# A change to a kernel

A Trainium2 kernel in raw Bass. Each change is traced through the code before it is run; then its result is given, and at the end why.

## The inputs

From the reference program:

~~~python
kernel_name = 'mk_conv_attn_hybrid_d2_conv_nchw128_622d8a'
~~~

The reference program's inputs, by name, type and shape:

~~~text
x: float32 [32, 128, 28, 28]
L0_conv_w_shift1: float32 [128, 128, 3, 3]
L0_conv_w_add1: float32 [128, 128, 3, 3]
L0_conv_bn1_gamma: float32 [128]
L0_conv_bn1_beta: float32 [128]
L0_conv_w_shift2: float32 [128, 128, 3, 3]
L0_conv_w_add2: float32 [128, 128, 3, 3]
L0_conv_bn2_gamma: float32 [128]
L0_conv_bn2_beta: float32 [128]
L1_attn_W: float32 [384, 128]
L1_attn_b: float32 [384]
L1_ffn_router_w: float32 [128, 8]
L1_ffn_router_b: float32 [8]
L1_ffn_expert_w: float32 [8, 128, 128]
L1_ffn_expert_b: float32 [8, 128]
~~~

## The kernel

This version passes the check below. Parts that the changes do not touch are left out, as marked.

~~~python
import numpy as np
import concourse.bass as bass
from concourse import mybir
from contextlib import ExitStack
F32 = mybir.dt.float32
U32 = mybir.dt.uint32
ALU = mybir.AluOpType
ACT = mybir.ActivationFunctionType
AX = mybir.AxisListType
C = 128
H = W = 28
HP, WP = H + 2, W + 2
# ... lines 13 to 23 left out
PER_GROUP = C // GROUPS
JS = 2
STEPS = PER_GROUP // JS
ACT_TAPS = 4
ACT_SLOTS, DVE_SLOTS = 5, 6
TILES = (
# ... lines 30 to 37 left out
def plan():
# ... lines 39 to 41 left out
    first, last = [len(TILES[0])] * JS, [0] * JS
    for q in range(len(TILES[0])):
        quad = []
        for g in range(GROUPS):
# ... lines 46 to 56 left out
            first[p], last[p] = min(first[p], q), max(last[p], q)
# ... lines 58 to 62 left out
    return quads, act, dve, first, last
# ... lines 64 to 75 left out
    before = []
# ... lines 77 to 86 left out
def adder_layer(nc, name, chunks, load_chunk, norm, w_shift, w_add, store, stats_out):
    ctx = ExitStack()
    with ctx:
        def sb(n, shape, dt=F32):
            return ctx.enter_context(nc.sbuf_tensor(f"{name}_{n}", shape, dt))
        def sem(n):
            return ctx.enter_context(nc.semaphore(f"{name}_{n}"))
# ... lines 94 to 112 left out
        psum = ctx.enter_context(nc.psum_tensor(f"{name}_psum", [C, 8, 512], F32))
        dist = psum[:, 0:BANKS, 0:BANK_PIX]
        piece_ps = psum[:, BANKS, 0:PIECE_PIX]
# ... lines 116 to 149 left out
        def over_chunks(eng, body):
            if chunks > 2:
                with eng.Fori(0, chunks // 2 - 1) as i:
# ... lines 153 to 156 left out
        def over_steps(eng, first, last, step):
            with eng.Fori(first, last) as jj:
# ... lines 159 to 161 left out
        def _(sp):
            sp.dma_start(wraw, w_shift).then_inc(weights_in, 16)
            sp.dma_start(wadd[:].rearrange("p g j t -> p (g j t)"), w_add).then_inc(weights_in, 16)
            sp.sem_inc(stored, 16 * store.dmas)
# ... lines 166 to 169 left out
            def chunk_io(c, parity, last_pair):
# ... lines 171 to 174 left out
                sp.sem_inc(passed, 1)
# ... lines 176 to 180 left out
        def _(pool):
# ... lines 182 to 192 left out
            def normalise(c):
                if norm is None:
                    return
                scale, shift = norm
                x = inner(xin)
                pool.wait_ge(input_in, 16 * LOADS * (c + 1))
                pool.sem_inc(passed, 1)
                pool.tensor_scalar(x, x, scale, shift, ALU.mult, ALU.add).then_inc(normed, 1)
                pool.wait_ge(normed, c * NORM_STEPS + 1)
                pool.sem_inc(passed, 1)
                pool.tensor_scalar(x, x, 0.0, None, ALU.max).then_inc(normed, 1)
            def stage(c, jj):
                for p in range(JS):
                    pool.wait_ge(quads_done, (c * STEPS + jj) * QUADS + LAST_QUAD[p] + 1)
                    pool.sem_inc(passed, 1)
# ... lines 208 to 213 left out
            def chunk_help(c, parity, more):
# ... lines 215 to 221 left out
                src = window(y[parity], ACT_TAPS)
                for n in range(BOX_STEPS):
                    if n:
                        pool.wait_ge(boxed, c * BOX_STEPS + n)
                        src = rows_of(box[:, :])
                    pool.tensor_tensor(rows_of(box[:, :]), src, window(y[parity], ACT_TAPS + 1 + n), ALU.add)\
# ... lines 228 to 231 left out
        def _(dve):
            dve.sem_inc(dve_kept, N_DVE_BANKS)
            dve.sem_inc(counted, BANKS)
# ... lines 235 to 242 left out
            link(dve.scalar_tensor_tensor(wbit, wpow, float(np.sqrt(np.float32(2))), wmag, ALU.mult, ALU.is_lt))
            link(dve.scalar_tensor_tensor(wpow, wbit, 1.0, wpow, ALU.add, ALU.mult))
            link(dve.scalar_tensor_tensor(wpow, wmag, THRESHOLD, wpow, ALU.is_ge, ALU.mult))
# ... lines 246 to 248 left out
            link(dve.tensor_tensor(wflat, wraw, wpow, ALU.add))
            link(dve.tensor_reduce(wsum_taps[:, :], wadd[:, :, :, ACT_TAPS:TAPS].rearrange("p g j t -> p (g j) t"),
                                   axis=AX.X, op=ALU.add))
            dve.wait_ge(wsum_done, 1)
            link(dve.tensor_copy(wsum[:, :], psum[:, BANKS, 0:1]))
# ... lines 254 to 258 left out
            def body(c, parity, more, jj):
                u = c * STEPS + jj
                sums = 0
                for t, (q, p, g, taps) in enumerate(DVE_PLAN):
# ... lines 263 to 268 left out
                    for tap in taps[1:]:
# ... lines 270 to 272 left out
                        ins = dve.scalar_tensor_tensor(tile, window(y[parity], tap), w_now[:, p, g, tap:tap + 1], tile,
                                                       ALU.max, ALU.add)
# ... lines 275 to 279 left out
            def chunk_work(c, parity, more):
                dve.wait_ge(piece_kept, BANKS + c * STEPS)
                dve.sem_inc(passed, 1)
                over_steps(dve, 0, STEPS, lambda jj: body(c, parity, more, jj))
                for b in range(1, BANKS, 2):
                    dve.wait_ge(sums_done, c * BANKS + b + 1)
                    dve.tensor_scalar(box[:, b * BANK_PIX:(b + 1) * BANK_PIX], dist[:, b, :], wsum[:, 0:1], None, ALU.add)\
# ... lines 287 to 296 left out
        def _(act):
            def body(c, parity, jj):
                u = c * STEPS + jj
                for t, (q, p, g, (tap,)) in enumerate(ACT_PLAN):
# ... lines 301 to 303 left out
                    act.activation(rows_of(act_ring[:, ACT_SLOT[t], :]), window(y[parity], tap), ACT.Abs,
                                   bias=w_now[:, p, g, tap:tap + 1], scale=-1.0).then_inc(act_tiles, 1)
            def chunk_work(c, parity, more):
                act.wait_ge(piece_kept, BANKS + c * STEPS)
                act.sem_inc(passed, 1)
                over_steps(act, 0, STEPS, lambda jj: body(c, parity, jj))
                for b in range(0, BANKS, 2):
                    act.wait_ge(sums_done, c * BANKS + b + 1)
                    act.activation(box[:, b * BANK_PIX:(b + 1) * BANK_PIX], dist[:, b, :], ACT.Identity,
                                   bias=wsum[:, 0:1], scale=1.0).then_inc(act_kept, 1)
            act.sem_inc(act_kept, N_ACT_BANKS)
# ... lines 315 to 318 left out
        def _(pe):
            pe.sem_inc(quads_done, QUADS)
            pe.wait_ge(cleared, 8)
            pe.wait_ge(wstep, 10)
            pe.matmul(psum[:, BANKS, 0:1], wsum_taps[:, :], ones[:, 0:1], start=True, stop=True).then_inc(wsum_done, 1)
            pe.wait_ge(wstep, 11)
            def piece(ps, row0, rows):
                for tap in range(TAPS):
                    last = pe.matmul(rows_of(ps), wq[:, tap, :], window(xin, tap, row0, rows),
                                     start=(tap == 0), stop=(tap == TAPS - 1))
                last.then_inc(piece_done, 1)
            def input_ready(c):
                if norm is None:
# ... lines 332 to 337 left out
            def body(c, parity, more, jj):
                u = c * STEPS + jj
                for q, quad in enumerate(QUAD_PLAN):
# ... lines 341 to 349 left out
                    for b in range(BANKS):
                        for g, (t, is_act, p) in enumerate(quad):
                            tile = act_ring[:, ACT_SLOT[t], :] if is_act else dve_ring[:, DVE_SLOT[t], :]
                            last = pe.matmul(dist[PER_GROUP * g:PER_GROUP * (g + 1), b, :],
# ... lines 354 to 356 left out
                    last.then_inc(quads_done, 1)
# ... lines 358 to 370 left out
                              stop=True, skip_group_check=True).then_inc(sums_done, 1)
            over_chunks(pe, chunk_work)
TOK = H * W
TT = 112
NT = TOK // TT
# ... lines 376 to 381 stand in the diff
DEN_EPS = 1e-6
def batch_norm_scale(nc, name, stats, gamma, beta, scale, shift):
    with (
        nc.sbuf_tensor(f"{name}_mv", [C, 2], F32) as mv,
        nc.sbuf_tensor(f"{name}_gb", [C, 2], F32) as gb,
        nc.sbuf_tensor(f"{name}_half", [C, 1], F32) as half,
        nc.sbuf_tensor(f"{name}_rstd", [C, 1], F32) as rstd,
        nc.semaphore(f"{name}_params_in") as params_in,
        nc.semaphore(f"{name}_mv_ready") as mv_ready,
        nc.semaphore(f"{name}_half_ready") as half_ready,
        nc.semaphore(f"{name}_rstd_ready") as rstd_ready,
        nc.semaphore(f"{name}_scaled") as scaled,
        nc.Block() as block,
    ):
# ... lines 396 to 400 left out
        def _(pool):
            pool.memset(half[:], -0.5).then_inc(half_ready, 1)
            pool.wait_ge(half_ready, 1)
            pool.wait_ge(mv_ready, 2)
            pool.tensor_tensor(rstd[:], mv[:, 1:2], half[:], ALU.pow).then_inc(rstd_ready, 1)
        @block.vector
        def _(dve):
            dve.bn_aggr(mv[:], stats[:].rearrange("p n s -> p (n s)")).then_inc(mv_ready, 1)
            dve.wait_ge(mv_ready, 1)
            dve.tensor_scalar(mv[:, 1:2], mv[:, 1:2], BN_EPS, None, ALU.add).then_inc(mv_ready, 1)
            dve.wait_ge(rstd_ready, 1)
            dve.wait_ge(params_in, 32)
            dve.tensor_tensor(scale, gb[:, 0:1], rstd[:], ALU.mult).then_inc(scaled, 1)
            dve.wait_ge(scaled, 1)
            dve.tensor_tensor(shift, mv[:, 0:1], scale, ALU.mult).then_inc(scaled, 1)
            dve.wait_ge(scaled, 2)
            dve.tensor_tensor(shift, gb[:, 1:2], shift, ALU.subtract).then_inc(scaled, 1)
def token_layer(nc, images, conv_image, x_image, scale, shift, wqkv, b_qkv, b_v, router_w, router_b,
                expert_w, expert_b, out_image):
    ctx = ExitStack()
    with ctx:
        def sb(n, shape, dt=F32):
            return ctx.enter_context(nc.sbuf_tensor(f"t_{n}", shape, dt))
        def sem(n):
            return ctx.enter_context(nc.semaphore(f"t_{n}"))
        ident = sb("ident", [C, C])
        causal = sb("causal", [TT, TT])
        minus_half = sb("minus_half", [TT, NT])
        rank = sb("rank", [TT, E])
# ... lines 430 to 435 stand in the diff
        w_expert = sb("w_expert", [C, E * C])
        bias_expert = sb("bias_expert", [NT * E, NT * C])
        conv_in = sb("conv_in", [C, TOK])
        x_in = sb("x_in", [C, TOK])
        pre = sb("pre", [C, TOK])
# ... lines 441 to 447 left out
        norm_a_ch = sb("norm_a_ch", [C, TOK])
        low = [sb(f"low_{s}", [C, TOK]) for s in "qk"]
# ... lines 450 to 452 left out
        v_tok = sb("v_tok", [TT, NT, V1])
# ... lines 454 to 457 left out
        t2 = sb("t2", [TT, NT, C])
# ... lines 459 to 463 left out
        norm_b_ch = sb("norm_b_ch", [C, TOK])
        prob = sb("prob", [TT, NT, E])
        work = sb("work", [TT, NT, E])
        mask1 = sb("mask1", [TT, NT, E])
        mask2 = sb("mask2", [TT, NT, E])
# ... lines 469 to 474 stand in the diff
        def by_channels(bank):
            return [(slice(0, SPLIT), psum[:, bank, 0:SPLIT]), (slice(SPLIT, TOK), psum[:, bank + 1, 0:TOK - SPLIT])]
        def ch_tile(bank, t):
            return psum[:, bank + t // PER_BANK, (t % PER_BANK) * TT:(t % PER_BANK + 1) * TT]
        def by_tokens(bank):
            return psum[0:TT, bank:bank + 2, :].rearrange("p b (t c) -> p (b t) c", c=C)[:, 0:NT, :]
        def tok_tile(bank, t):
            return psum[0:TT, bank + t // PER_BANK, (t % PER_BANK) * C:(t % PER_BANK + 1) * C]
        def score_tile(t):
            return psum[0:TT, t // PER_BANK, (t % PER_BANK) * TT:(t % PER_BANK + 1) * TT]
        def state_tile(t):
            return psum[:, 2 + t // O_BANK, (t % O_BANK) * V1:(t % O_BANK + 1) * V1]
        def o_tile(t):
            return psum[0:TT, t // O_BANK, (t % O_BANK) * V1:(t % O_BANK + 1) * V1]
        def cols(t):
            return slice(t * TT, (t + 1) * TT)
        T01, B23, EXPERTS, B67 = 0, 2, 4, 6
        logits_ps = psum[0:TT, B67, 0:NT * E].rearrange("p (t e) -> p t e", e=E)
        gate_ps = psum[0:NT * E, B67 + 1, 0:TT]
        consts_in = sem("consts_in")
        const_made = sem("const_made")
        const_sum = sem("const_sum")
        loaded = sem("loaded")
        pre_ready = sem("pre_ready")
# ... lines 499 to 507 left out
        qk_ps = sem("qk_ps")
        low_ready = sem("low_ready")
        exp_ready = sem("exp_ready")
        qk_ready = sem("qk_ready")
        v_ps = sem("v_ps")
        v_ready = sem("v_ready")
# ... lines 514 to 524 left out
        rstd_b_ready = sem("rstd_b_ready")
        norm_b_ready = sem("norm_b_ready")
        norm_b_ps = sem("norm_b_ps")
        norm_b_ch_ready = sem("norm_b_ch_ready")
        logits_made = sem("logits_made")
        gate_step = sem("gate_step")
# ... lines 531 to 550 stand in the diff
            def load(n):
                sp.dma_start(conv_in[:, :], conv_image(n)).then_inc(loaded, 16)
                sp.dma_start(x_in[:, :], x_image(n)).then_inc(loaded, 16)
            def keep(n):
                sp.wait_ge(out_ch_ready, n + 2)
                sp.dma_start(out_image(n), out_ch[:, :]).then_inc(out_stored, 16)
            sp.sem_inc(out_stored, 16)
            load(0)
            sp.dma_start(w_qkv[:].rearrange("p s c -> p (s c)"), wqkv).then_inc(consts_in, 16)
            sp.dma_start(bias_qk[:, :], b_qkv).then_inc(consts_in, 16)
            sp.dma_start(bias_v[:, :], b_v).then_inc(consts_in, 16)
            sp.dma_start(w_router[:, :], router_w).then_inc(consts_in, 16)
            sp.dma_start(bias_router[:, :], router_b).then_inc(consts_in, 16)
            sp.dma_start(w_expert[:, :], expert_w).then_inc(consts_in, 16)
            sp.wait_ge(const_made, 8)
            for t in range(NT):
# ... lines 567 to 577 stand in the diff
        CONSTS = 16 * (6 + NT)
        @block.gpsimd
        def _(pool):
            pool.memset(ident[:], 0.0).then_inc(const_made, 1)
            pool.memset(causal[:], 1.0).then_inc(const_made, 1)
            pool.memset(minus_half[:], -0.5).then_inc(const_made, 1)
            pool.memset(bias_expert[:], 0.0).then_inc(const_made, 1)
            pool.memset(v_tok[:, :, C:V1], 1.0).then_inc(const_made, 1)
            pool.memset(rank[:], 1.0).then_inc(const_made, 1)
            pool.wait_ge(const_made, 6)
            pool.affine_select(out=ident[:], in_=ident[:], compare_op=ALU.not_equal, fill=1.0, base=0,
# ... lines 589 to 591 left out
            for e in range(E - 1):
                pool.memset(rank[:, e:e + 1], float(E - e)).then_inc(const_made, 1)
            def rstd(n, stat, mv, var, var_made, out, ready):
                pool.wait_ge(stat, 2 * NT * (n + 1))
                pool.sem_inc(passed, 1)
                pool.tensor_scalar(var[:], mv[:, :, 1], LN_EPS, None, ALU.add).then_inc(var_made, 1)
                pool.wait_ge(var_made, n + 1)
                pool.tensor_tensor(out[:], var[:], minus_half[:], ALU.pow).then_inc(ready, 1)
            def rstd_of_a(n):
# ... lines 601 to 610 stand in the diff
                dve.wait_ge(loaded, 32 * (n + 1))
                dve.scalar_tensor_tensor(pre[:, :], conv_in[:, :], scale, x_in[:, :], ALU.mult, ALU.add)\
                    .then_inc(pre_ready, 1)
            def stats(n, src, st, mv, stat):
                for t in range(NT):
                    dve.bn_stats(st[:, t, :], src[:, t, :]).then_inc(stat, 1)
                for t in range(NT):
                    if t == 0:
                        dve.wait_ge(stat, 2 * NT * n + NT)
                        dve.sem_inc(passed, 1)
                    dve.bn_aggr(mv[:, t, :], st[:, t, :]).then_inc(stat, 1)
            def normalise(src, mv, rstd, out, ready):
                for t in range(NT):
                    last = dve.tensor_scalar(out[:, t, :], src[:, t, :], mv[:, t, 0:1], rstd[:, t:t + 1],
                                             ALU.subtract, ALU.mult)
                last.then_inc(ready, 1)
            def a_stats(n):
                dve.wait_ge(t_tok_ready, n + 1)
                stats(n, t_tok, st_a, mv_a, stat_a)
# ... lines 630 to 641 stand in the diff
                    for at, ps in by_channels(bank):
                        last = dve.scalar_tensor_tensor(qk[s][:, at], ps, bias_qk1[:, s:s + 1], low[s][:, at],
                                                        ALU.add, ALU.max)
# ... lines 645 to 651 stand in the diff
                dve.wait_ge(score_ps, n + 1)
                mask = causal[:, :].rearrange("p (o c) -> p o c", o=1)
                for t, k in ((0, PER_BANK), (PER_BANK, NT - PER_BANK)):
                    last = dve.tensor_tensor(score[:, t:t + k, :],
                                             psum[0:TT, t // PER_BANK, 0:k * TT].rearrange("p (t c) -> p t c", c=TT),
                                             mask.broadcast_to((TT, k, TT)), ALU.mult)
                last.then_inc(score_ready, 1)
            def a_state(n):
                dve.wait_ge(state_ps, n + 1)
                dve.tensor_copy(state[:, 1, :], state_tile(0)).then_inc(state_step, 1)
                for t in range(2, NT):
                    dve.wait_ge(state_step, (NT - 1) * n + t - 1)
                    dve.tensor_tensor(state[:, t, :], state_tile(t - 1), state[:, t - 1, :], ALU.add)\
                        .then_inc(state_step, 1)
            def a_out(n):
                dve.wait_ge(o_ps, n + 1)
                full = psum[0:TT, 0:2, 0:O_BANK * V1].rearrange("p b (t c) -> p b t c", c=V1)[:, :, :, C:V1]
                dve.tensor_scalar(den[:, 0:6].rearrange("p (b t o) -> p b t o", b=2, o=1), full, DEN_EPS, None, ALU.add)\
                    .then_inc(den_step, 1)
                dve.tensor_scalar(den[:, 6:7], o_tile(6)[:, C:V1], DEN_EPS, None, ALU.add).then_inc(den_step, 1)
                dve.wait_ge(den_step, 3 * n + 2)
                dve.reciprocal(rden[:, :], den[:, 0:NT]).then_inc(den_step, 1)
                dve.wait_ge(den_step, 3 * n + 3)
                for t in range(NT):
                    last = dve.scalar_tensor_tensor(t2[:, t, :], o_tile(t)[:, 0:C], rden[:, t:t + 1], t_tok[:, t, :],
                                                    ALU.mult, ALU.add)
                last.then_inc(t2_ready, 1)
            def b_stats(n):
                dve.wait_ge(t2_ready, n + 1)
                stats(n, t2, st_b, mv_b, stat_b)
            def b_norm(n):
                dve.wait_ge(rstd_b_ready, n + 1)
                normalise(t2, mv_b, rstd_b, norm_b, norm_b_ready)
            def b_router(n):
                at = [0]
                def step(ins):
                    at[0] += 1
                    ins.then_inc(gate_step, 1)
                    dve.wait_ge(gate_step, GATE_STEPS * n + at[0])
                def per_expert(x):
                    return x.rearrange("p (t o) -> p t o", o=1).broadcast_to((TT, NT, E))
                ranks = rank[:, :].rearrange("p (o e) -> p o e", o=1).broadcast_to((TT, NT, E))
                biases = bias_router[:, :].rearrange("p (o e) -> p o e", o=1).broadcast_to((TT, NT, E))
                some, first, second, total = (top[:, i, :] for i in range(4))
                def highest(out, x):
                    step(dve.tensor_reduce(out, x[:, :, :], axis=AX.X, op=ALU.max))
                dve.wait_ge(logits_made, n + 1)
                step(dve.tensor_tensor(prob[:, :, :], logits_ps, biases, ALU.add))
                highest(some, prob)
                step(dve.tensor_tensor(prob[:, :, :], prob[:, :, :], per_expert(some), ALU.subtract))
                dve.wait_ge(prob_exp, n + 1)
                step(dve.tensor_reduce(total, prob[:, :, :], axis=AX.X, op=ALU.add))
                step(dve.reciprocal(total, total))
                step(dve.tensor_tensor(prob[:, :, :], prob[:, :, :], per_expert(total), ALU.mult))
                for value, mask in ((first, mask1), (second, mask2)):
                    highest(value, prob)
                    step(dve.tensor_tensor(work[:, :, :], prob[:, :, :], per_expert(value), ALU.is_equal))
                    step(dve.tensor_tensor(work[:, :, :], work[:, :, :], ranks, ALU.mult))
                    highest(some, work)
                    step(dve.tensor_tensor(mask[:, :, :], work[:, :, :], per_expert(some), ALU.is_equal))
                    if mask is mask1:
                        step(dve.scalar_tensor_tensor(prob[:, :, :], mask[:, :, :], -2.0, prob[:, :, :], ALU.mult, ALU.add))
                step(dve.tensor_tensor(total, first, second, ALU.add))
                step(dve.reciprocal(total, total))
                step(dve.tensor_tensor(first, first, total, ALU.mult))
                step(dve.tensor_tensor(second, second, total, ALU.mult))
                step(dve.tensor_tensor(gate[:, :, :], mask1[:, :, :], per_expert(first), ALU.mult))
                step(dve.tensor_tensor(work[:, :, :], mask2[:, :, :], per_expert(second), ALU.mult))
# ... lines 720 to 777 stand in the diff
                act.wait_ge(pre_ready, n + 1)
                act.activation(t_ch[:, :], pre[:, :], ACT.Relu, bias=shift, scale=1.0).then_inc(t_ch_ready, 1)
            def a_t_tok(n):
                act.wait_ge(t_ps, n + 1)
                act.copy(t_tok[:, :, :], by_tokens(T01)).then_inc(t_tok_ready, 1)
            def keep_channels(out, bank, made, at_least, ready):
                act.wait_ge(made, at_least)
                for at, ps in by_channels(bank):
                    last = act.copy(out[:, at], ps)
                last.then_inc(ready, 1)
# ... lines 788 to 796 stand in the diff
            def b_norm(n):
                keep_channels(norm_b_ch, B67, norm_b_ps, n + 1, norm_b_ch_ready)
            def b_prob(n):
                act.wait_ge(gate_step, GATE_STEPS * n + 3)
                act.activation(prob[:, :, :], prob[:, :, :], ACT.Exp).then_inc(prob_exp, 1)
# ... lines 802 to 834 stand in the diff
                pe.wait_ge(ready, at_least)
                for t in range(NT):
                    last = pe.transpose(ch_tile(bank, t), src[:, t, :], ident[0:TT, 0:TT])
                last.then_inc(made, 1)
            def to_tokens(src, bank, made):
                for t in range(NT):
                    last = pe.transpose(tok_tile(bank, t), src[:, cols(t)], ident[:, :])
                last.then_inc(made, 1)
            def a_t(n):
                pe.wait_ge(t_ch_ready, n + 1)
                if not isinstance(n, int) or n > 0:
                    pe.wait_ge(t2_ready, n)
                to_tokens(t_ch, T01, t_ps)
            def a_norm(n):
                to_channels(norm_a, B23, norm_a_ready, n + 1, norm_a_ps)
            def a_qk(n):
                pe.wait_ge(norm_a_ch_ready, n + 1)
                for s, bank in ((0, T01), (1, B23)):
                    for at, ps in by_channels(bank):
# ... lines 854 to 871 stand in the diff
            def a_out(n):
                pe.wait_ge(score_ready, n + 1)
                pe.wait_ge(state_step, (NT - 1) * (n + 1))
                for t in range(NT):
                    last = pe.matmul(o_tile(t), score[:, t, :], v_tok[:, t, :], start=True, stop=(t == 0))
                    if t:
                        last = pe.matmul(o_tile(t), q_ch[:, cols(t)], state[:, t, :], start=False, stop=True)
                last.then_inc(o_ps, 1)
            def b_norm(n):
                pe.wait_ge(out_ch_ready, n + 1)
                to_channels(norm_b, B67, norm_b_ready, n + 1, norm_b_ps)
            def b_router(n):
                pe.wait_ge(norm_b_ch_ready, n + 1)
                for t in range(NT):
                    last = pe.matmul(logits_ps[:, t, :], norm_b_ch[:, cols(t)], w_router[:, :], start=True, stop=True)
                last.then_inc(logits_made, 1)
            def b_gates(n):
# ... lines 889 to 940 stand in the diff
        self.x = x
    def __call__(self, sp, xin, chunk, done):
        view = xin[:].rearrange("p (h n) w -> p h n w", n=IMGS)
        for n in range(IMGS):
            sp.dma_start(view[:, 1:1 + H, n, 1:1 + W],
# ... lines 946 to 968 left out
def build(nc, x, w_shift1, w_add1, gamma1, beta1, w_shift2, w_add2, gamma2, beta2, wqkv, b_qkv, b_v, router_w,
          router_b, expert_w, expert_b, out):
    images = x.shape[0]
    chunks = images // IMGS
    kept1 = nc.dram_tensor("kept1", (chunks, C, PIX), F32).ap()
    kept2 = nc.dram_tensor("kept2", (images, C, TOK), F32).ap()
    def image_of(t):
        return lambda n: t[bass.ds(n, 1)].rearrange("o c x -> (o c) x")
    with (
        nc.sbuf_tensor("stats1", [C, chunks * BANKS, 6], F32) as stats1,
        nc.sbuf_tensor("stats2", [C, chunks * BANKS, 6], F32) as stats2,
        nc.sbuf_tensor("bn1", [C, 2], F32) as bn1,
        nc.sbuf_tensor("bn2", [C, 2], F32) as bn2,
    ):
# ... lines 983 to 987 left out
        token_layer(nc, images, image_of(kept2), image_of(x.rearrange("n c h w -> n c (h w)")), bn2[:, 0:1],
                    bn2[:, 1:2], wqkv, b_qkv, b_v.broadcast_to((TT, C)), router_w, router_b.broadcast_to((TT, E)),
                    expert_w, expert_b, image_of(out.rearrange("n c h w -> n c (h w)")))
def kernel(x, L0_conv_w_shift1, L0_conv_w_add1, L0_conv_bn1_gamma, L0_conv_bn1_beta, L0_conv_w_shift2,
# ... lines 992 to 1001 left out
    arrays = {
# ... lines 1003 to 1009 left out
        "router_w": L1_ffn_router_w, "router_b": np.asarray(L1_ffn_router_b).reshape(1, E),
        "expert_w": np.asarray(L1_ffn_expert_w).transpose(1, 0, 2).reshape(C, E * C), "expert_b": L1_ffn_expert_b,
# ... lines 1012 to 1018 left out
~~~

## The check

Each version is built for the chip and then run in the instruction-level simulator with its race detector on. The run must end, and the outputs must be finite and agree with the reference within bounds. A version can fail by a data race, a semaphore race, a deadlock, NaN or inf, wrong values, a read of memory that it has not written, or a refusal by the build. The simulator fills memory that was never written with NaN and refuses most reads of bytes that still belong to an earlier tile.

## Change 1, to the kernel above

~~~diff
--- before.py
+++ after.py
@@ -376,6 +376,9 @@
 PER_BANK = 4
 SPLIT = PER_BANK * TT
 E = 8
+ACT_E = 3
+DVE_E = E - ACT_E
+DVE_AT = (PER_BANK - ACT_E, DVE_E)
 V1 = C + 1
 O_BANK = 3
 LN_EPS = 1e-5
@@ -430,6 +433,7 @@
         w_qkv = sb("w_qkv", [C, 3, C])
         bias_qk = sb("bias_qk", [C, 3])
         bias_qk1 = sb("bias_qk1", [C, 3])
+        minus_bias = sb("minus_bias", [C, 3])
         bias_v = sb("bias_v", [TT, C])
         w_router = sb("w_router", [C, E])
         bias_router = sb("bias_router", [TT, E])
@@ -469,6 +473,7 @@
         top = sb("top", [TT, 4, NT])
         gate = sb("gate", [TT, NT, E])
         gate_t = sb("gate_t", [NT * E, TT])
+        scaled = sb("scaled", [TT, NT, ACT_E, C])
         t3 = sb("t3", [TT, NT, C])
         out_ch = sb("out_ch", [C, TOK])
         psum = ctx.enter_context(nc.psum_tensor("t_psum", [C, 8, 512], F32))
@@ -531,20 +536,26 @@
         prob_exp = sem("prob_exp")
         gate_t_made = sem("gate_t_made")
         gate_t_ready = sem("gate_t_ready")
-        bias_made = sem("bias_made")
         expert_made = sem("expert_made")
         acc_step = sem("acc_step")
+        scaled_ready = sem("scaled_ready")
         out_ps = sem("out_ps")
         out_ch_ready = sem("out_ch_ready")
         out_stored = sem("out_stored")
         passed = sem("passed")
         GATE_STEPS = 24
-        ACC_STEPS = NT * (E + 1)
-        def pipelined(eng, attention_first, both, experts_last):
-            attention_first(0)
-            with eng.Fori(0, images - 1) as i:
-                both(i + 1, i)
-            experts_last(images - 1)
+        ACC_STEPS = NT * DVE_E
+        def pipelined(eng, pre, phase1, phase2):
+            pre(0)
+            phase1(0, None)
+            phase2(0, None, 1)
+            phase1(1, 0)
+            with eng.Fori(0, images - 2) as i:
+                phase2(i + 1, i, i + 2)
+                phase1(i + 2, i + 1)
+            phase2(images - 1, images - 2, None)
+            phase1(None, images - 1)
+            phase2(None, images - 1, None)
         block = ctx.enter_context(nc.Block())
         @block.sync
         def _(sp):
@@ -567,11 +578,10 @@
                 sp.dma_start(bias_expert[t * E:(t + 1) * E, t * C:(t + 1) * C], expert_b).then_inc(consts_in, 16)
             sp.wait_ge(pre_ready, 1)
             load(1)
-            if images > 2:
-                with sp.Fori(0, images - 2) as i:
-                    sp.wait_ge(pre_ready, i + 2)
-                    load(i + 2)
-                    keep(i)
+            with sp.Fori(0, images - 2) as i:
+                sp.wait_ge(pre_ready, i + 2)
+                load(i + 2)
+                keep(i)
             keep(images - 2)
             keep(images - 1)
             sp.wait_ge(out_stored, 16 * (images + 1))
@@ -601,10 +611,16 @@
                 rstd(n, stat_a, mv_a, var_a, var_a_made, rstd_a, rstd_a_ready)
             def rstd_of_b(n):
                 rstd(n, stat_b, mv_b, var_b, var_b_made, rstd_b, rstd_b_ready)
-            def both(a, b):
-                rstd_of_b(b)
-                rstd_of_a(a)
-            pipelined(pool, rstd_of_a, both, rstd_of_b)
+            def pre(n):
+                pass
+            def phase1(c, a):
+                if a is not None:
+                    rstd_of_b(a)
+                if c is not None:
+                    rstd_of_a(c)
+            def phase2(a, b, c):
+                pass
+            pipelined(pool, pre, phase1, phase2)
         @block.vector
         def _(dve):
             def a_pre(n):
@@ -630,12 +646,6 @@
             def a_norm(n):
                 dve.wait_ge(rstd_a_ready, n + 1)
                 normalise(t_tok, mv_a, rstd_a, norm_a, norm_a_ready)
-            def a_low(n):
-                for s, bank in ((0, T01), (1, B23)):
-                    dve.wait_ge(qk_ps, 2 * n + s + 1)
-                    for at, ps in by_channels(bank):
-                        last = dve.tensor_scalar(low[s][:, at], ps, bias_qk[:, s:s + 1], 0.0, ALU.add, ALU.min)
-                    last.then_inc(low_ready, 1)
             def a_elu(n):
                 for s, bank in ((0, T01), (1, B23)):
                     dve.wait_ge(exp_ready, 2 * n + s + 1)
@@ -645,7 +655,7 @@
                     last.then_inc(qk_ready, 1)
             def a_v(n):
                 dve.wait_ge(v_ps, n + 1)
-                dve.tensor_tensor(v_tok[:, :, 0:C], by_tokens(T01),
+                dve.tensor_tensor(v_tok[:, :, 0:C], by_tokens(EXPERTS),
                                   bias_v[:, :].rearrange("p (o c) -> p o c", o=1).broadcast_to((TT, NT, C)), ALU.add)\
                     .then_inc(v_ready, 1)
             def a_scores(n):
@@ -720,58 +730,55 @@
                 step(dve.tensor_tensor(gate[:, :, :], gate[:, :, :], work[:, :, :], ALU.add))
                 assert at[0] == GATE_STEPS
             def b_tile(n, t):
-                for e in range(E):
-                    if e % PER_BANK == 0:
+                for e in range(ACT_E, E):
+                    if e == ACT_E or e % PER_BANK == 0:
                         dve.wait_ge(expert_made, 2 * NT * n + 2 * t + e // PER_BANK + 1)
-                    if e:
-                        dve.wait_ge(acc_step, ACC_STEPS * n + (E + 1) * (t + 1) + e)
-                    src = t3 if e else t2
+                    if e > ACT_E:
+                        dve.wait_ge(acc_step, ACC_STEPS * n + DVE_E * (t + 1) + e - ACT_E)
+                    src = t3 if e > ACT_E else t2
                     dve.scalar_tensor_tensor(
                         t3[:, t, :], psum[0:TT, EXPERTS + e // PER_BANK, (e % PER_BANK) * C:(e % PER_BANK + 1) * C],
                         gate[:, t, e:e + 1], src[:, t, :], ALU.mult, ALU.add).then_inc(acc_step, 1)
-                dve.wait_ge(acc_step, ACC_STEPS * n + (E + 1) * (t + 1) + E)
-                if t == 0:
-                    dve.wait_ge(bias_made, n + 1)
-                dve.tensor_tensor(t3[:, t, :], tok_tile(B67, t), t3[:, t, :], ALU.add).then_inc(acc_step, 1)
-            def attention(n):
-                a_pre(n)
-                a_stats(n)
-                a_norm(n)
-                a_low(n)
-                a_elu(n)
-                a_v(n)
-                a_scores(n)
-                a_state(n)
-                a_out(n)
-            def both(a, b):
-                a_pre(a)
-                b_stats(b)
-                a_stats(a)
-                b_norm(b)
-                a_norm(a)
-                b_router(b)
-                a_low(a)
-                b_tile(b, 0)
-                a_elu(a)
-                a_v(a)
-                b_tile(b, 1)
-                a_scores(a)
-                a_state(a)
-                for t in range(2, NT):
-                    b_tile(b, t)
-                a_out(a)
-            def experts(n):
-                b_stats(n)
-                b_norm(n)
-                b_router(n)
-                for t in range(NT):
-                    b_tile(n, t)
-            dve.sem_inc(acc_step, E + 1)
+            def phase1(c, a):
+                if a is not None:
+                    b_stats(a)
+                if c is not None:
+                    a_stats(c)
+                if a is not None:
+                    b_norm(a)
+                if c is not None:
+                    a_norm(c)
+                if a is not None:
+                    b_router(a)
+                if c is not None:
+                    a_v(c)
+                    a_elu(c)
+            def phase2(a, b, c):
+                if b is not None:
+                    b_tile(b, 0)
+                if a is not None:
+                    a_scores(a)
+                if b is not None:
+                    b_tile(b, 1)
+                if a is not None:
+                    a_state(a)
+                if b is not None:
+                    for t in range(2, 4):
+                        b_tile(b, t)
+                if c is not None:
+                    a_pre(c)
+                if b is not None:
+                    for t in range(4, NT):
+                        b_tile(b, t)
+                if a is not None:
+                    a_out(a)
+            dve.sem_inc(acc_step, DVE_E)
             dve.wait_ge(consts_in, CONSTS)
             dve.wait_ge(const_made, 8 + E - 1)
             dve.tensor_scalar(bias_qk1[:, :], bias_qk[:, :], 1.0, None, ALU.add).then_inc(const_sum, 1)
-            dve.wait_ge(const_sum, 1)
-            pipelined(dve, attention, both, experts)
+            dve.tensor_scalar(minus_bias[:, :], bias_qk[:, :], -1.0, None, ALU.mult).then_inc(const_sum, 1)
+            dve.wait_ge(const_sum, 2)
+            pipelined(dve, a_pre, phase1, phase2)
         @block.scalar
         def _(act):
             def a_relu(n):
@@ -788,9 +795,14 @@
             def a_norm(n):
                 keep_channels(norm_a_ch, B23, norm_a_ps, n + 1, norm_a_ch_ready)
             def a_exp(n):
+                for s, bank in ((0, T01), (1, B23)):
+                    act.wait_ge(qk_ps, 2 * n + s + 1)
+                    for at, ps in by_channels(bank):
+                        last = act.activation(low[s][:, at], ps, ACT.Relu, bias=minus_bias[:, s:s + 1], scale=-1.0)
+                    last.then_inc(low_ready, 1)
                 for s in range(2):
                     act.wait_ge(low_ready, 2 * n + s + 1)
-                    act.activation(low[s][:, :], low[s][:, :], ACT.Exp).then_inc(exp_ready, 1)
+                    act.activation(low[s][:, :], low[s][:, :], ACT.Exp, scale=-1.0).then_inc(exp_ready, 1)
             def a_k(n):
                 act.wait_ge(k_ps, n + 1)
                 act.copy(k_tok[:, :, :], by_tokens(B23)).then_inc(k_tok_ready, 1)
@@ -802,33 +814,47 @@
             def b_gate(n):
                 act.wait_ge(gate_t_made, n + 1)
                 act.copy(gate_t[:, :], gate_ps).then_inc(gate_t_ready, 1)
+            def b_tile(n, t):
+                act.wait_ge(expert_made, 2 * NT * n + 2 * t + 1)
+                for e in range(ACT_E):
+                    last = act.activation(scaled[:, t, e, :], psum[0:TT, EXPERTS, e * C:(e + 1) * C], ACT.Copy,
+                                          scale=gate[:, t, e:e + 1])
+                last.then_inc(scaled_ready, 1)
             def b_out(n):
                 act.wait_ge(out_stored, 16 * (n + 1))
                 keep_channels(out_ch, B67, out_ps, n + 1, out_ch_ready)
-            def attention(n):
-                a_relu(n)
-                a_t_tok(n)
-                a_norm(n)
-                a_exp(n)
-                a_k(n)
-            def both(a, b):
-                a_relu(a)
-                a_t_tok(a)
-                b_norm(b)
-                a_norm(a)
-                b_prob(b)
-                b_gate(b)
-                a_exp(a)
-                a_k(a)
-                b_out(b)
-            def experts(n):
-                b_norm(n)
-                b_prob(n)
-                b_gate(n)
-                b_out(n)
+            def phase1(c, a):
+                if c is not None:
+                    a_t_tok(c)
+                if a is not None:
+                    b_norm(a)
+                if c is not None:
+                    a_norm(c)
+                if a is not None:
+                    b_prob(a)
+                if c is not None:
+                    a_exp(c)
+                if a is not None:
+                    b_gate(a)
+            def phase2(a, b, c):
+                if b is not None:
+                    b_tile(b, 0)
+                if a is not None:
+                    a_k(a)
+                if b is not None:
+                    for t in range(1, 4):
+                        b_tile(b, t)
+                if c is not None:
+                    a_relu(c)
+                if b is not None:
+                    for t in range(4, NT):
+                        b_tile(b, t)
+                    b_out(b)
             act.sem_inc(out_ch_ready, 1)
+            act.sem_inc(scaled_ready, 1)
+            act.wait_ge(const_sum, 2)
             act.preload_act_table(ACT.Exp)
-            pipelined(act, attention, both, experts)
+            pipelined(act, a_relu, phase1, phase2)
         @block.tensor
         def _(pe):
             def to_channels(src, bank, ready, at_least, made):
@@ -854,18 +880,19 @@
                         last = pe.matmul(ps, w_qkv[:, s, :], norm_a_ch[:, at], start=True, stop=True)
                     last.then_inc(qk_ps, 1)
             def a_v(n):
-                pe.wait_ge(qk_ready, 2 * n + 1)
                 for t in range(NT):
-                    last = pe.matmul(tok_tile(T01, t), norm_a_ch[:, cols(t)], w_qkv[:, 2, :], start=True, stop=True)
+                    last = pe.matmul(tok_tile(EXPERTS, t), norm_a_ch[:, cols(t)], w_qkv[:, 2, :], start=True, stop=True)
                 last.then_inc(v_ps, 1)
+            def a_k(n):
                 pe.wait_ge(qk_ready, 2 * n + 2)
                 to_tokens(k_ch, B23, k_ps)
             def a_scores(n):
-                pe.wait_ge(v_ready, n + 1)
                 for t in range(NT):
                     last = pe.matmul(score_tile(t), k_ch[:, cols(t)], q_ch[:, cols(t)], start=True, stop=True)
                 last.then_inc(score_ps, 1)
+            def a_state(n):
                 pe.wait_ge(k_tok_ready, n + 1)
+                pe.wait_ge(v_ready, n + 1)
                 for t in range(NT - 1):
                     last = pe.matmul(state_tile(t), k_tok[:, t, :], v_tok[:, t, :], start=True, stop=True)
                 last.then_inc(state_ps, 1)
@@ -889,52 +916,68 @@
                 pe.wait_ge(gate_step, GATE_STEPS * (n + 1))
                 pe.sem_inc(passed, 1)
                 pe.transpose(gate_ps, gate[:, :, :].rearrange("p t e -> p (t e)"), ident[0:TT, 0:TT]).then_inc(gate_t_made, 1)
-                pe.wait_ge(gate_t_ready, n + 1)
-                for b, k in ((0, PER_BANK), (1, NT - PER_BANK)):
-                    last = pe.matmul(psum[0:TT, B67 + b, 0:k * C], gate_t[:, :],
-                                     bias_expert[:, b * PER_BANK * C:(b * PER_BANK + k) * C], start=True, stop=True)
-                last.then_inc(bias_made, 1)
             def b_experts(n, t):
                 for half in range(2):
-                    pe.wait_ge(acc_step, ACC_STEPS * n + (E + 1) * t + PER_BANK * (half + 1))
+                    if half == 0:
+                        pe.wait_ge(scaled_ready, NT * n + t + 1)
+                    if DVE_AT[half]:
+                        pe.wait_ge(acc_step, ACC_STEPS * n + DVE_E * t + DVE_AT[half])
                     pe.matmul(psum[0:TT, EXPERTS + half, :], norm_b_ch[:, cols(t)],
-                              w_expert[:, half * PER_BANK * C:(half + 1) * PER_BANK * C], start=True, stop=True)                        .then_inc(expert_made, 1)
-            def b_out(n):
-                to_channels(t3, B67, acc_step, ACC_STEPS * (n + 1) + E + 1, out_ps)
-            def attention(n):
-                a_t(n)
-                a_norm(n)
-                a_qk(n)
-                a_v(n)
-                a_scores(n)
-                a_out(n)
-            def both(a, b):
-                a_t(a)
-                b_norm(b)
-                a_norm(a)
-                b_router(b)
-                a_qk(a)
-                b_gates(b)
-                b_experts(b, 0)
-                a_v(a)
-                b_experts(b, 1)
-                a_scores(a)
-                b_experts(b, 2)
-                b_experts(b, 3)
-                a_out(a)
-                for t in range(4, NT):
-                    b_experts(b, t)
-                b_out(b)
-            def experts(n):
-                b_norm(n)
-                b_router(n)
-                b_gates(n)
-                for t in range(NT):
-                    b_experts(n, t)
-                b_out(n)
+                              w_expert[:, half * PER_BANK * C:(half + 1) * PER_BANK * C], start=True, stop=True)\
+                        .then_inc(expert_made, 1)
+            def b_sum(n, t):
+                if t == 0:
+                    pe.wait_ge(gate_t_ready, n + 1)
+                pe.matmul(ch_tile(B67, t), bias_expert[:, t * C:(t + 1) * C], gate_t[:, :], start=True, stop=False)
+                pe.wait_ge(scaled_ready, NT * n + t + 2)
+                for e in range(ACT_E):
+                    pe.matmul(ch_tile(B67, t), scaled[:, t, e, :], ident[0:TT, 0:TT], start=False, stop=False)
+                pe.wait_ge(acc_step, ACC_STEPS * n + DVE_E * (t + 2))
+                last = pe.matmul(ch_tile(B67, t), t3[:, t, :], ident[0:TT, 0:TT], start=False, stop=True)
+                if t == NT - 1:
+                    last.then_inc(out_ps, 1)
+            def pre(n):
+                pass
+            def phase1(c, a):
+                if c is not None:
+                    a_t(c)
+                if a is not None:
+                    b_norm(a)
+                if c is not None:
+                    a_norm(c)
+                if a is not None:
+                    b_router(a)
+                if c is not None:
+                    a_qk(c)
+                    a_v(c)
+                if a is not None:
+                    b_gates(a)
+            def phase2(a, b, c):
+                if a is not None:
+                    pe.wait_ge(v_ready, a + 1)
+                if b is not None:
+                    b_experts(b, 0)
+                if a is not None:
+                    a_k(a)
+                    a_scores(a)
+                if b is not None:
+                    b_experts(b, 1)
+                if a is not None:
+                    a_state(a)
+                if b is not None:
+                    b_sum(b, 0)
+                    b_experts(b, 2)
+                    b_sum(b, 1)
+                if a is not None:
+                    a_out(a)
+                if b is not None:
+                    for t in range(3, NT):
+                        b_experts(b, t)
+                        b_sum(b, t - 1)
+                    b_sum(b, NT - 1)
             pe.wait_ge(consts_in, CONSTS)
             pe.wait_ge(const_made, 8 + E - 1)
-            pipelined(pe, attention, both, experts)
+            pipelined(pe, pre, phase1, phase2)
 class ImageLoads:
     dmas = IMGS
     def __init__(self, x):
~~~

### Trace

1. Hunks in order.
- Constants: `ACT_E = 3`, `DVE_E = 5`, `DVE_AT = (1, 5)`.
- New SBUF: `minus_bias` [128, 3], `scaled` [112, 7, 3, 128], 10752 bytes per partition.
- `bias_made` goes, `scaled_ready` comes. `ACC_STEPS` becomes 35. `pipelined` becomes pre / phase1 / phase2.
- SP: the `images > 2` guard goes.
- Pool: the same two rstd helpers in phase1.
- DVE: `a_low` goes; `a_v` reads banks 4-5; `b_tile` covers experts 3..7 with no bias add; new order; `minus_bias` is made.
- ACT: `a_exp` makes `low` with Relu; new `b_tile` for experts 0..2; new order.
- PE: `a_v` writes banks 4-5; `a_k` and `a_state` are split out; `b_experts` waits change; `b_sum` accumulates the output in banks 6-7; new order.

2. Schedule. `pre(0)`, `phase1(0,None)`, `phase2(0,None,1)`, `phase1(1,0)`, then per trip `phase2(i+1,i,i+2)` and `phase1(i+2,i+1)`, then `phase2(N-1,N-2,None)`, `phase1(None,N-1)`, `phase2(None,N-1,None)`. Each image gets pre, attention part one, part two, router and experts exactly once, in that order. The local `def pre` on Pool and PE shadows the buffer `pre` only there; DVE `a_pre` and ACT `a_relu` still see the buffer.

3. Counts of `acc_step`. The seed is 5. `b_tile(n,t)` for e>3 waits 35n+5(t+1)+e-3; at n=0, t=0, e=4 that is 6 = seed plus one. At t=6, e=7 it is 39, and 39 increments exist by then. PE `b_experts` t=0 waits 1 and 5, met by the seed. At t=1 it waits 6 (expert 3 of tile 0 has left bank 4) and 10 (all of tile 0). For n=1, t=0: 36 and 40, where image 0 ends at 40. `b_sum(n,t)` waits 35n+5(t+2): 10 for tile 0 and 40 for tile 6. All agree.

4. Counts of `scaled_ready`. The seed is 1. `b_experts` t=0 half 0 waits 7n+1 and t=1 waits 7n+2, after ACT tile 0. `b_sum` tile 6 waits 7n+8, which is all seven. `expert_made`: ACT waits 14n+2t+1, DVE the same at e=3 and +2 at e=4. PE makes two per tile. These close.

5. Does anything overwrite `scaled`, `t3`, `gate` or `gate_t` early? ACT tile t of n+1 waits for `expert_made` 14(n+1)+2t+1, which PE produces after `b_sum(n, NT - 1)` on its own queue; MATMULs complete in program order (the Trainium skill, TensorE page). That covers `scaled` and `t3`. `gate` is rewritten in `b_router(n+1)` behind `logits_made`, which PE issues after `b_sum(n,6)` waited for all ACT and DVE tiles. `gate_t` waits for `gate_t_made`, later on PE too. The first ACT read of `gate` follows PE's `gate_step` wait in `b_gates`.

6. Banks 4-5. PE `a_v(c)` writes them in phase1; the previous readers are the expert tiles, which `b_sum(...,6)` waited for. The next expert write follows `pe.wait_ge(v_ready, a + 1)`. In the final phase2 a is None, but the last `v_ready` was waited one phase2 earlier. Closed.

7. Banks 0-3. `a_scores` lost its `v_ready` wait, but V no longer sits in banks 0-1. Their occupant is the q projection, read by ACT Relu and DVE `a_elu`. `a_k` just before waits `qk_ready` 2n+2, and that follows `exp_ready`, itself behind both Relus. `a_k` writes banks 2-3 under the same wait. `a_state` waits `k_tok_ready` before reusing them and `v_ready` for `v_tok`. `a_out` waits `score_ready` and `state_step` 6(n+1), before writing banks 0-2. Closed.

8. Banks 6-7. Norm b is read by ACT before the logits; `gate_step` 24 covers the DVE read of the logits; `gate_t_ready` covers ACT's read of bank 7 before `b_sum(b,0)`. ACT reads again only on `out_ps`, and the next `b_norm` waits `out_ch_ready`. Each sum group runs from start=True to stop=True before the next begins. A later start clears the bits of the bank, not the data (PSUM page of the Trainium skill), so finished tiles stay intact.

9. Arithmetic of the sum. `bias_expert[:, t*C:(t+1)*C]` is [56,128], `gate_t` is [56,112], output [128,112]; the block-diagonal load picks tile t's gates. `scaled` [112,128] against the identity [112,112] transposes and adds. `t3` holds t2 plus experts 3..7. The total is the old output. `ch_tile` columns match `by_channels`, 448 and 336.

10. ELU. Relu(-x-b) = -min(x+b,0); Exp with scale -1 gives exp(min(x+b,0)). `a_elu` takes the max with x+b+1. `minus_bias` is ready at `const_sum` 2, which ACT waits for. Exp follows `low_ready` on the same engine. `low` is rewritten only after `qk_ps` of the next image, behind `qk_ready`. Closed.

11. Does phase2 block? PE: experts0, `a_k`, scores, experts1, state, sum0, experts2, sum1, `a_out`, experts3... DVE: tile0, scores, tile1, state, tiles 2-3, pre, tiles 4-6, out. ACT: tile0, k, tiles 1-3, relu, tiles 4-6, out. Experts1 needs only tile0 on both engines. State needs ACT k, which follows ACT tile0. Experts3 sits behind `a_out`, whose scores and state DVE finished before tile 2. `a_pre(i+2)` needs `load(i+2)`, issued before `keep(i)`; it waits `pre_ready` i+2, given in the previous phase2. No cycle.

12. Does phase1 block? ACT `b_norm(a)` needs DVE `b_norm(a)` behind `a_stats(c)`, which needs ACT `a_t_tok(c)`, issued first. `b_prob` precedes `a_exp`, and `b_gate` comes last; DVE `b_router` needs `logits_made` and `prob_exp`. DVE `a_v` before `a_elu` matches PE `a_qk` then `a_v`, with no wait between. No cycle.

13. `t2`: DVE `a_out(a)` writes it after all tiles of b, whose e=3 reads are completed through `acc_step` waits. `t_tok(c)` is written after PE waited `t2_ready` c. Closed.

14. Operands: ACT Copy with a [112,1] scale from SBUF and a PSUM input is the engine's per-partition scale form. The DVE op has one PSUM input. Relu, Copy and Exp share the Exp set.

15. Bank 4 is shared by two readers: ACT reads columns 0:384 and DVE reads 384:512, both released by `expert_made` 14n+2t+1. Nothing orders them. The PSUM page counts ScalarE read against VectorE read on one bank and quadrant as a collision. The bytes are disjoint and neither access writes. Whether the simulator's detector counts two reads is not settled by the code; the chip itself would be at risk here.

16. Weighing. All byte-level hazards, counts and orders close. The riskiest new access is PE's overwrite of bank 4 in `b_experts`, closed by `pe.wait_ge(scaled_ready, NT * n + t + 1)` together with the `DVE_AT[half]` wait. The remaining exposure is the read-read bank sharing of step 15. A detector of conflicting accesses would normally need a write, so a pass is forecast with that reservation.

Verdict before the run: it passes the check (chance of passing: 64 in 100).

### Result

The version failed with a data race.

~~~text
PsumBankConflict: PSUM bank conflict (core 0): Activation READ(t_psum) and the earlier DVE READ(t_psum) both use PSUM bank 4, partitions 0-31, and nothing orders them: the earlier instruction is DVE instruction #10790 and engine Activation is only synchronized with DVE instructions through #10785.
Prior Instruction I-9783 : DVE TensorScalarPtr wait:S[t_expert_made]>=R[DVE_tmp_9780] out=[dt.float32@t_t3_set:[[896, 112], [1, 128]]] in=[dt.float32@t_psum_set+2432:[[4096, 112], [1, 128]], dt.float32@t_gate_set+3:[[56, 112], [1, 1]], dt.float32@t_t2_set:[[896, 112], [1, 128]]] op0=AluOpType.mult reverse0=False op1=AluOpType.add reverse1=False apply_transpose=False is_tensor_scalar_addr=False is_scalar_tensor_tensor=True is_tensor_tensor_scan=False negate_second_output=False  update:S[t_acc_step]++1
Current Instruction I-10489 : ACT Activation wait:S[t_expert_made]>=R[Activation_tmp_10486] out=[dt.float32@t_scaled_set:[[2688, 112], [1, 128]]] in=[dt.float32@t_psum_set+2048:[[4096, 112], [1, 128]], 0, dt.float32@t_gate_set:[[56, 112], [1, 1]], 0] func=ActivationFunctionType.Copy 
~~~

## Trying a fix

Step 15 found it: bank 4, tile 0, DVE expert 3 (`t_psum_set+2432`) against ACT expert 0 (`+2048`); ACT is synchronized through #10785, short of #10790. The line is `ACT_E = 3`. Splitting at the bank boundary removes the second reader without adding a wait.

~~~diff
--- before.py
+++ after.py
@@ -377,5 +377,5 @@
 SPLIT = PER_BANK * TT
 E = 8
-ACT_E = 3
+ACT_E = 4
 DVE_E = E - ACT_E
 DVE_AT = (PER_BANK - ACT_E, DVE_E)
~~~

ACT alone reads experts in bank 4, DVE alone in bank 5. The counts follow: DVE_E 4, ACC_STEPS 28, DVE_AT (0, 4). Zero skips the bank 4 `acc_step` wait, which `scaled_ready` replaces. Tile 0 waits 4, the seed; its `b_sum` waits 8. `scaled` grows from 10752 to 14336 bytes per partition, likely within SBUF. The main risk is a later fault that this stop in image 0 hid. Chance of passing: 84 in 100.

The patched version passed the check.

The run passed, which confirms that the conflict on bank 4 is gone, that the recounted waits hold together and that the larger `scaled` fits; the patched version was not run on a chip. The patch cures the fault, since in the expert tiles banks 4 and 5 now have one reading engine each, and no wait is added. It gives up the 3/5 split: expert 3 moves from DVE to ACT, and `scaled` takes 3584 bytes more per partition.

## Why change 1 failed

The PSUM page of the Trainium skill decides the case: two different engines on one bank and quadrant at once collide, reads against reads and disjoint columns included. In `token_layer` of the first kernel DVE alone read banks 4 and 5, so no second reader existed.

A chip would be harmed when the reads overlap. The page measured `PSUM_COLLISION`, status 1004 and mostly wrong data for this pairing. This kernel was not run on one.

The trace in hindsight. Step 16 went wrong, building on what step 15 left open. Step 15 found the pair, said "Nothing orders them" and cited the PSUM rule, but did not settle whether the detector counts two reads. Step 16 assumed that "A detector of conflicting accesses would normally need a write", which nothing supports.

The check lists a data race among its failures. The rule that step 15 cited, together with the equal `expert_made` thresholds of ACT and of DVE at e=3 in step 4, showed the hazard for the chip before the run. That the detector counts two reads is shown by the message.

Step 6 closed banks 4-5 after weighing only writes against readers, and never one reader against the other. The counts in steps 3 and 4 recount correctly, but they order PE against each reader and not ACT against DVE.

To carry over. When work on a PSUM tile is split between two engines, check that the split falls on a bank boundary or a 32-partition quadrant boundary, or that a semaphore orders the two engines, even where both only read disjoint columns.
